# A change to a kernel

A Trainium2 kernel in Tile for eight cores. Each change is traced through the code before it is run; then its result is given, and at the end why.

## The inputs

From the reference program:

~~~python
kernel_name = 'mk_conv_seq_d2_conv_nchw256_44b6dc'
~~~

The reference program's inputs, by name, type and shape, before any split over the cores:

~~~text
x: bfloat16 [4, 256, 56, 56]
L0_conv_w_theta: bfloat16 [128, 256]
L0_conv_b_theta: bfloat16 [128]
L0_conv_w_phi: bfloat16 [128, 256]
L0_conv_b_phi: bfloat16 [128]
L0_conv_w_g: bfloat16 [128, 256]
L0_conv_b_g: bfloat16 [128]
L0_conv_w_rec: bfloat16 [256, 128]
L0_conv_b_rec: bfloat16 [256]
L0_conv_bn_gamma: bfloat16 [256]
L0_conv_bn_beta: bfloat16 [256]
L0_conv_bn_mean: bfloat16 [256]
L0_conv_bn_var: bfloat16 [256]
L1_conv_in_proj_w1: bfloat16 [1024, 256]
L1_conv_conv_w1: bfloat16 [512, 4]
L1_conv_conv_b1: bfloat16 [512]
L1_conv_x_proj_w1: bfloat16 [48, 512]
L1_conv_dt_proj_w1: bfloat16 [512, 16]
L1_conv_dt_proj_b1: bfloat16 [512]
L1_conv_A_log1: bfloat16 [512, 16]
L1_conv_D1: bfloat16 [512]
L1_conv_out_proj_w1: bfloat16 [256, 512]
L1_conv_in_proj_w2: bfloat16 [1024, 256]
L1_conv_conv_w2: bfloat16 [512, 4]
L1_conv_conv_b2: bfloat16 [512]
L1_conv_x_proj_w2: bfloat16 [48, 512]
L1_conv_dt_proj_w2: bfloat16 [512, 16]
L1_conv_dt_proj_b2: bfloat16 [512]
L1_conv_A_log2: bfloat16 [512, 16]
L1_conv_D2: bfloat16 [512]
L1_conv_out_proj_w2: bfloat16 [256, 512]
L1_conv_cat_conv_w: bfloat16 [256, 512]
L1_conv_cat_conv_b: bfloat16 [256]
~~~

## The kernel

This version passes the check below. Parts that the changes do not touch are left out, as marked.

~~~python
import numpy as np
import concourse.bass as bass
import concourse.tile as tile
from concourse import mybir
from concourse.kernels import custom_comms
BF = mybir.dt.bfloat16
F16 = mybir.dt.float16
F32 = mybir.dt.float32
ALU = mybir.AluOpType
AF = mybir.ActivationFunctionType
AX = mybir.AxisListType
T = 14
CH = 392
N = 3136
def input_shard_spec():
    b = ("core_a", "core_b")
    return {
        "x": (b, None, None, None),
        "L0_conv_w_rec": ("hbm", None),
        "L0_conv_b_rec": ("hbm",),
        "L0_conv_bn_gamma": ("hbm",),
        "L0_conv_bn_beta": ("hbm",),
# ... lines 23 to 43 left out
def kernel(tc, ins, outs):
# ... lines 45 to 48 left out
    def dram(name, shape):
        return nc.dram_tensor(name, list(shape), BF)
    zD = dram("zD", (128, N))
    YFP = dram("YFP", (2, 128, N))
    YG = dram("YG", (2, 2, 128, N))
    OD = dram("OD", (128, N))
    OG = dram("OG", (8, 128, N))
    UDm = [dram(f"UDm{i}", (4, 56, 7, 4, 128)) for i in range(2)]
    YDm = [dram(f"YDm{i}", (4, 56, 7, 4, 128)) for i in range(2)]
    DTP = [dram(f"DTP{k}", (4, 8, 4, 32, 4, 56)) for k in range(2)]
# ... lines 59 to 61 left out
    ):
        tab_d = nc.inline_tensor(_tables())
        tab = cst.tile([128, 128 + 7 + 119 + 119], BF, name="tab")
# ... lines 65 to 69 left out
        hA = [ph.tile([128, 2, 512], F32, name=f"hA{k}") for k in range(2)]
        P0 = ph.tile([128, 2, 512], F32, name="P0")
        P1 = ph.tile([128, 2, 512], F32, name="P1")
        hb = [hA[0][:, 0, :], hA[0][:, 1, :], hA[1][:, 0, :]]
        PS = hA[1][:, 1, :]
        ring = [P0, P1, hA[0], hA[1]]
        rn = [0]
        def work():
            rn[0] += 1
            return ring[rn[0] % 4]
        evac_n = [0]
        def evac(o, i):
            evac_n[0] += 1
            if evac_n[0] % 2:
                nc.scalar.copy(o, i)
            else:
                nc.vector.tensor_copy(o, i)
        main = tc.sbuf_pool(name="main", bufs=1)
        mw = main.__enter__()
        ones = mw.tile([1, CH], BF, name="ones392")
        nc.vector.memset(ones[:], 1.0)
        uT = cst.tile([128, 2, 59, 28], BF, name="uT")
        nc.vector.memset(uT[:, :, 0:3, :], 0.0)
        Rt = [mw.tile([128, 8, 224], BF, name=f"R{k}") for k in range(3)]
        Wb = [mw.tile([126, 14, 4, 119], BF, name=f"W{k}") for k in range(2)]
        mt = [[mw.tile([126, 2, 4, 128], BF, name=f"m{c}_{k}") for k in range(2)] for c in range(4)]
# ... lines 96 to 101 left out
        WT = [None, None]
        def weights_load(i):
            n = str(i + 1)
            L = {}
            def wl():
                return mw.tile([128, 1024], BF, name="wl", tag="wl", bufs=3)
            L["wx"] = wl()[:].rearrange("p (b f) -> p b f", b=4)
            wsrc = L1["in_proj_w" + n].rearrange("(b p) f -> p b f", p=128)
            nc.scalar.dma_start(L["wx"], wsrc[:, 0:4])
            L["wz"] = wl()[:].rearrange("p (b f) -> p b f", b=4)
            nc.scalar.dma_start(L["wz"], wsrc[:, 4:8])
            L["wo"] = wl()[:].rearrange("p (b d) -> p b d", b=2)
            nc.scalar.dma_start(L["wo"], L1["out_proj_w" + n].rearrange("(b p) d -> p b d", p=128))
            L["xp"] = mw.tile([48, 512], BF, name="xp")
            nc.scalar.dma_start(L["xp"][:], L1["x_proj_w" + n][:, :])
            L["dtw"] = mw.tile([128, 4, 16], BF, name="dtw")
            nc.scalar.dma_start(L["dtw"][:], L1["dt_proj_w" + n].rearrange("(b p) r -> p b r", p=128))
            L["sm"] = sm = mw.tile([128, 4, 7], BF, name="sm")
            nc.gpsimd.dma_start(sm[:, :, 0:4], L1["conv_w" + n].rearrange("(b p) k -> p b k", p=128))
            L["cbr"] = mw.tile([1, 512], BF, name="cbl")
            nc.gpsimd.dma_start(L["cbr"][:], L1["conv_b" + n][:].unsqueeze(0))
            nc.gpsimd.dma_start(sm[:, :, 6:7], L1["D" + n].rearrange("(b p) -> p b", p=128).unsqueeze(2))
            L["ar"] = ar = mw.tile([128, 32, 16], BF, name="ar")
            nc.gpsimd.memset(ar[:], 0.0)
            al = L1["A_log" + n].rearrange("(i r q) n -> r q i n", r=4, q=4)
            for r in range(4):
                for q in range(4):
                    p0 = 32 * r + q * 7
                    eng = nc.gpsimd
                    eng.dma_start(ar[p0:p0 + 7, :, :], al[r, q].unsqueeze(0).to_broadcast((7, 32, 16)))
            return L
        def weights_gen(i, L, tiles):
            W = {}
            WT[i] = W
            sm = L["sm"]
            W["cbr"] = mw.tile([1, 512], BF, name="cbr", tag="cbr", bufs=2)
            nc.gpsimd.tensor_scalar(W["cbr"][:], L["cbr"][:], 0.5, None, ALU.mult)
            smh = mw.tile([128, 4, 4], BF, name="smh")
            nc.gpsimd.tensor_scalar(smh[:], sm[:, :, 0:4], 0.5, None, ALU.mult)
            W["dD"] = mw.tile([128, 4, 128], BF, name="dD", tag="dD", bufs=2)
            WX = mw.tile([128, 2, 4, 512], BF, name="WX", tag="WX", bufs=1)
            WZ = mw.tile([128, 2, 512], BF, name="WZ", tag="WZ", bufs=1)
            W["X"], W["Z"] = WX, WZ
            ae = mw.tile([128, 32, 16], F32, name="ae")
            nc.scalar.activation(ae[:], L["ar"][:], AF.Exp)
            W["A"] = [None] * 4
            ve = nc.vector if i == 0 else nc.gpsimd
            def mkA(b):
                AS = mw.tile([128, 8, 119], BF, name="AS", tag="AS", bufs=5)
                ve.memset(AS[:], 0.0)
                ve.tensor_tensor(AS[:].rearrange("p d (s n) -> p d s n", n=17)[:, :, :, 0:16],
                                        ae[:, b * 8:b * 8 + 8, :].unsqueeze(2).to_broadcast((128, 8, 7, 16)),
                                        maskA.rearrange("p (s n) -> p s n", n=17)[:, :, 0:16].unsqueeze(1).to_broadcast((128, 8, 7, 16)),
                                        ALU.mult)
                W["A"][b] = AS
            W["mkA"] = mkA
            for b in range(4):
                dg = mw.tile([128, 4, 128], BF, name="dg", tag="dg", bufs=2)
                ve.tensor_tensor(dg[:], ident.unsqueeze(1).to_broadcast((128, 4, 128)),
                                        smh[:, b, :].unsqueeze(2).to_broadcast((128, 4, 128)), ALU.mult)
                for f in range(2):
                    ps = tiles()
                    nc.tensor.matmul(ps, L["wx"][:, b, f * 128:f * 128 + 128],
                                     dg[:].rearrange("p k d -> p (k d)"), start=True, stop=True)
                    evac(WX[:, f, :, b * 128:b * 128 + 128], ps.rearrange("p (k d) -> p k d", k=4))
                    yield
            for f in range(2):
                ps = tiles()
                for b in range(4):
                    nc.tensor.matmul(ps[:, b * 128:b * 128 + 128], L["wz"][:, b, f * 128:f * 128 + 128], ident, start=True, stop=True)
                nc.scalar.mul(WZ[:, f, :], ps, 0.5)
                yield
            ps = tiles()
            for b in range(4):
                nc.tensor.matmul(ps[:, b * 48:b * 48 + 48], L["xp"][:, b * 128:b * 128 + 128], tab[0:48, 0:48], start=True, stop=True)
            XP = mw.tile([128, 4, 48], BF, name="XP", tag="XP", bufs=1)
            evac(XP[:], ps[:, 0:192].rearrange("p (b c) -> p b c", b=4))
            yield
            ps = tiles()
            for b in range(4):
                nc.tensor.matmul(ps[0:16, b * 128:b * 128 + 128], L["dtw"][:, b, :], ident, start=True, stop=True)
            XC = mw.tile([128, 4, 119], BF, name="XC", tag="XC", bufs=1)
            nc.gpsimd.memset(XC[:], 0.0)
            for b in range(4):
                nc.gpsimd.tensor_copy(XC[:, b, :].rearrange("p (s n) -> p s n", n=17)[:, :, 0:16],
                                      XP[:, b, 32:48].unsqueeze(1).to_broadcast((128, 7, 16)))
            DT = mw.tile([17, 512], BF, name="DTW", tag="DTW", bufs=2)
            evac(DT[0:16, :], ps[0:16, :])
            nc.gpsimd.dma_start(DT[16:17, :], L1["dt_proj_b" + str(i + 1)][:].unsqueeze(0))
            W["P"], W["C"], W["DT"] = XP, XC, DT
            yield
            WO = mw.tile([128, 4, 256], BF, name="WO", tag="WO", bufs=2)
# ... lines 194 to 204 left out
        def weights(i):
            for _ in weights_gen(i, WL0, lambda: work()[:, 0, :]):
                pass
            for b in range(4):
                WT[i]["mkA"](b)
            return WT[i]
        WL0 = weights_load(0)
        with tc.sbuf_pool(name="l0", bufs=1) as l0:
            xin = ins["x"].rearrange("b c h w -> (b c) (h w)")
            xk = xin.rearrange("(k p) n -> p k n", p=128)
            xb = l0.tile([128, 2, N], BF, name="xb")
# ... lines 216 to 221 left out
            xo = l0.tile([128, N], BF, name="xo")
            nc.scalar.dma_start(xo[:], xin[bass.ds((pid % 2) * 128, 128), :])
            wpg = l0.tile([128, 2, 256], BF, name="wpg")
            nc.scalar.dma_start(wpg[:, 0, :], L0["w_phi"][:, :])
            nc.scalar.dma_start(wpg[:, 1, :], L0["w_g"][:, :])
            wth = l0.tile([128, 256], BF, name="wth")
            nc.scalar.dma_start(wth[:], L0["w_theta"][:, :])
            wrec = l0.tile([128, 128], BF, name="wrec")
            nc.scalar.dma_start(wrec[:], L0["w_rec"][:, :])
            bpg = l0.tile([1, 256], BF, name="bpg")
            nc.scalar.dma_start(bpg[:, 0:128], L0["b_phi"][:].unsqueeze(0))
            nc.scalar.dma_start(bpg[:, 128:256], L0["b_g"][:].unsqueeze(0))
            vec = l0.tile([128, 6], BF, name="vec")
            for k, nm in enumerate(("bn_var", "bn_gamma", "bn_beta", "bn_mean", "b_rec", "b_theta")):
                nc.scalar.dma_start(vec[:, k:k + 1], L0[nm][:].unsqueeze(1))
            vf = l0.tile([128, 6], F32, name="vf")
            nc.vector.tensor_copy(vf[:], vec[:])
            sd = l0.tile([128, 4], F32, name="sd")
# ... lines 240 to 242 left out
            inv = l0.tile([128, 1], F32, name="inv")
# ... lines 244 to 250 left out
            wpgT = l0.tile([128, 2, 256], BF, name="wpgT")
            nc.vector.tensor_copy(wpgT[:], ps[:, 0, :].rearrange("p (k c) -> p k c", k=2))
            wrecT = l0.tile([128, 128], BF, name="wrecT")
            nc.vector.tensor_copy(wrecT[:], ps[:, 1, 0:128])
            pg = l0.tile([112, 28, 256], BF, name="pg")
# ... lines 256 to 268 left out
            sT = l0.tile([128, 128], BF, name="sT")
# ... lines 270 to 272 left out
            V = l0.tile([128, 128], BF, name="V")
# ... lines 274 to 278 left out
            PT = l0.tile([128, 2, 128], BF, name="PT")
            nc.vector.tensor_copy(PT[:], ps[:, 0, 0:256].rearrange("p (k c) -> p k c", k=2))
            qv = l0.tile([128, 4], F32, name="qv")
# ... lines 282 to 285 left out
            for c in range(4):
# ... lines 287 to 291 left out
                tmp = l0.tile([128, 2, CH], F32, name="tmp", tag="tmp", bufs=2)
                nc.scalar.activation(tmp[:], ps[:, :, 0:CH], AF.Identity, bias=qv[:, 3:4], scale=inv[:])
                zt = l0.tile([128, 2, CH], BF, name="zt", tag="zt", bufs=2)
                sl = slice(c * 2 * CH, (c + 1) * 2 * CH)
                nc.vector.tensor_tensor(zt[:], tmp[:], xo[:, sl].rearrange("p (a b) -> p a b", a=2), ALU.add)
                nc.sync.dma_start(zD[:, sl], zt[:].rearrange("p a b -> p (a b)"))
            WT[0] = weights(0)
            ztok = l0.tile([112, 14, 256], BF, name="ztok")
            nc.sync.dma_start(ztok[:], zD[:, :].flatten().rearrange("(a p f) -> p a f", p=112, f=256))
            for g0 in range(0, 14, 4):
                nb = min(4, 14 - g0)
                ps = work()
                for f in range(2):
                    for b in range(nb):
                        nc.tensor.matmul(ps[:, f, b * 112:b * 112 + 112], ztok[:, g0 + b, f * 128:f * 128 + 128],
                                         tab[0:112, 0:112], start=True, stop=True)
                for f in range(2):
                    evac(uT[:, f, 3:59, g0 * 2:(g0 + nb) * 2], ps[:, f, 0:nb * 112].rearrange("p (s t) -> p t s", t=56))
        units = [(i, c) for i in range(2) for c in range(4)]
        st = {}
        OFF = [0, 3, 7, 10]
        mn = tc.sbuf_pool(name="mn", bufs=1)
        mnp = mn
        mn = mnp.__enter__()
        dtr = mn.tile([17, CH], BF, name="dtr", tag="dtr", bufs=1)
        nc.vector.memset(dtr[:], 1.0)
        pp = [P1[:, 0, :], P1[:, 1, :]]
        pn = [0]
        def ptile():
            pn[0] += 1
            return pp[pn[0] % 2]
        def prep(u):
            i, c = units[u]
            W = WT[i]
            d = st[u] = {}
            xs = mn.tile([128, 4, CH], BF, name="xs", tag="xs", bufs=1)
            zs = mn.tile([128, 4, CH], BF, name="zs", tag="zs", bufs=1)
            XSD = dram(f"XSD{u}", (2, 128, 4, CH))
            d["XSD"] = XSD
            for hb in range(8):
                b = hb % 4
                ps = ptile()[:, 0:CH]
                if hb < 4:
                    nc.tensor.matmul(ps, W["cbr"][:, b * 128:b * 128 + 128], ones[:], start=True, stop=False)
                    for f in range(2):
                        for tap in range(4):
                            nc.tensor.matmul(ps, W["X"][:, f, tap, b * 128:b * 128 + 128],
                                             uT[:, f, c * T + tap:c * T + tap + T, :].rearrange("p t s -> p (t s)"),
                                             start=False, stop=(f == 1 and tap == 3))
                            if tap % 2 == 1 and (f, tap) != (1, 3):
                                yield
                else:
                    for f in range(2):
                        nc.tensor.matmul(ps, W["Z"][:, f, b * 128:b * 128 + 128],
                                         uT[:, f, c * T + 3:c * T + 3 + T, :].rearrange("p t s -> p (t s)"),
                                         start=(f == 0), stop=(f == 1))
                th = mn.tile([128, CH], F32, name="th", tag="th", bufs=2)
                nc.scalar.activation(th[:], ps, AF.Tanh)
                nc.vector.scalar_tensor_tensor((xs if hb < 4 else zs)[:, b, :], th[:], 1.0, ps, ALU.add, ALU.mult)
                yield
            nc.gpsimd.dma_start(XSD[0], xs[:])
            ps = ptile()[0:16, 0:CH]
            for b in range(4):
                nc.tensor.matmul(ps, W["P"][:, b, 0:16], xs[:, b, :], start=(b == 0), stop=(b == 3))
                if b == 1:
                    yield
            nc.scalar.copy(dtr[0:16, :], ps)
            yield
            dt = mn.tile([128, 4, 7, 4, T], BF, name="dt", tag="e3", bufs=2)
            for hh in range(2):
                for k in range(2):
                    b = hh * 2 + k
                    nc.tensor.matmul(P1[:, k, 0:CH], W["DT"][:, b * 128:b * 128 + 128], dtr[:], start=True, stop=True)
                for k in range(2):
                    nc.scalar.activation(dt[:, hh * 2 + k].rearrange("p s g t -> p t (s g)"),
                                         P1[:, k, 0:CH].rearrange("p (t k) -> p t k", t=T), AF.Softplus)
                if hh == 0:
                    yield
            yield
            D = DTP[u % 2]
            for b in range(4):
                for q in range(4):
                    nc.sync.dma_start(D[b].rearrange("i r p q c -> (i r) p q c")[:, q * 7:q * 7 + 7, q, :],
                                        dt[q:128:4, b].rearrange("p s g t -> p s (g t)"))
            uu = mn.tile([128, 4, T, 28], BF, name="uu", tag="e3", bufs=2)
            for b in range(4):
                nc.gpsimd.tensor_tensor(uu[:, b], dt[:, b].rearrange("p s g t -> p t (s g)"),
                                        xs[:, b, :].rearrange("p (t k) -> p t k", t=T), ALU.mult)
            yield
            ps = ptile()[0:119, 0:CH]
            for b in range(4):
                nc.tensor.matmul(ps, W["C"][:, b, :], xs[:, b, :], start=(b == 0), stop=(b == 3))
                if b == 1:
                    yield
            cr = mn.tile([119, CH], BF, name="cr", tag="cr", bufs=1)
            nc.scalar.copy(cr[:], ps)
            d["cr"] = cr
            yield
            ps = ptile()
            for blk in range(4):
                for b in range(4):
                    nc.tensor.matmul(ps[0:98, blk * 32:blk * 32 + 32], xs[:, b, blk * 98:blk * 98 + 98],
                                     W["P"][:, b, 16:48], start=(b == 0), stop=(b == 3))
                if blk == 1:
                    yield
            bcf = mn.tile([98, 4, 32], F32, name="bcf", tag="bcf", bufs=1)
            nc.scalar.copy(bcf[:], ps[0:98, 0:128].rearrange("p (a b) -> p a b", a=4))
            bct = mn.tile([98, 4, 17], BF, name="bct", tag="bct", bufs=1)
            prod = mn.tile([98, 4, 16], F32, name="prod", tag="prod", bufs=1)
            cbs = mn.tile([98, 4, 1], F32, name="cbs", tag="cbs", bufs=1)
            nc.gpsimd.tensor_copy(bct[:, :, 0:16], bcf[:, :, 0:16])
            nc.gpsimd.tensor_tensor(prod[:], bcf[:, :, 0:16], bcf[:, :, 16:32], ALU.mult)
            nc.vector.tensor_reduce(cbs[:], prod[:], AX.X, ALU.add)
            nc.gpsimd.tensor_copy(bct[:, :, 16:17], cbs[:])
            BCD = dram(f"BCD{u}", (CH, 17))
            nc.gpsimd.dma_start(BCD.rearrange("(b p) n -> p b n", p=98), bct[:])
            d["BCD"] = BCD
            yield
            ut = mn.tile([98, 4, 512], BF, name="ut", tag="tk", bufs=1)
            uf = uu[:].rearrange("p b t k -> p b (t k)")
            for blk in range(4):
                ps = ptile()
                for b in range(4):
                    nc.tensor.matmul(ps[0:98, b * 128:b * 128 + 128], uf[:, b, blk * 98:blk * 98 + 98], ident, start=True, stop=True)
                evac2(ut[:, blk, :], ps[0:98])
                yield
            for k in range(4):
                nc.gpsimd.dma_start(UDm[i][k].rearrange("t s g e -> (t s g) e")[c * CH:(c + 1) * CH].rearrange("(b p) e -> p b e", p=98),
                                    ut[:, :, k * 128:k * 128 + 128])
            nc.gpsimd.dma_start(XSD[1], zs[:])
        def evac2(o, i):
            nc.scalar.copy(o, i)
        def wbuild(u):
            d = st[u]
            Wt = Wb[u % 2]
            o = Wt[0:119].rearrange("p t g (s n) -> p t g s n", n=17)
            crv = d["cr"][:].rearrange("p (t s g) -> p t g s", s=7, g=4)
            for g in range(4):
                nc.gpsimd.tensor_tensor(o[:, :, g, :, 16], crv[:, :, g, :],
                                        maskC[0:119].unsqueeze(1).to_broadcast((119, T, 7)), ALU.mult)
            src = d["BCD"].rearrange("(t s g) n -> s t g n", s=7, g=4)
            for s in range(7):
                nc.gpsimd.dma_start(Wt[119 + s:120 + s, :, :, s * 17:s * 17 + 17], src[s:s + 1])
        def rload(u, b):
            R = Rt[(u * 4 + b) % 3]
            st[u]["R", b] = R
            nc.gpsimd.dma_start(R[:], DTP[u % 2][b].rearrange("i r p q c -> (r p) i (q c)"))
        jn = [0]
        JOBS = []
# ... lines 441 to 443 left out
        def job(u, b, J):
            i, c = units[u]
            d = st[u]
            AS = WT[i]["A"][b]
            if J == 0:
                d["a", b] = mn.tile([119, 8, 4, 224], F16, name="a", tag="a", bufs=5)
            a = d["a", b]
            R = d["R", b]
            jp, r0, nr = JOBS[J]
            ps = [P0[:, 0, :], P0[:, 1, :]] if nr == 2 else [PS]
            for sl in range(2):
                for rh in range(nr):
                    r = r0 + rh
                    il = jp * 2 + sl
                    nc.tensor.matmul(ps[rh][0:119, sl * 224:sl * 224 + 224].rearrange("p (g q t) -> p q g t", g=4, q=4),
                                     AS[32 * r:32 * r + 28, il, :],
                                     R[32 * r:32 * r + 28, il, :].rearrange("p (q g t) -> p q g t", q=4, g=4),
                                     start=True, stop=True)
            src = P0[0:119, :, 0:448] if nr == 2 else PS[0:119, 0:448].unsqueeze(1)
            nc.scalar.activation(a[:, jp * 2:jp * 2 + 2, r0:r0 + nr, :].rearrange("p s r x -> p r s x"),
                                 src.rearrange("p r (s x) -> p r s x", s=2), AF.Exp)
        def mtile(i, c, p):
            return mt[c][(p + i) % 2]
        def uin(i, c, p):
            g0, g1 = max(2 * p - 1, 0), min(2 * p + 1, 56)
            s0 = g0 - (2 * p - 1)
            m = mtile(i, c, p)
            nc.sync.dma_start(m[119:126, s0:s0 + g1 - g0].rearrange("p t g e -> p t (g e)"),
                              UDm[i][c, g0:g1].rearrange("t s g e -> s t (g e)"))
        def yout(i, c, p):
            m = mtile(i, c, p)
            nc.sync.dma_start(YDm[i][c, 2 * p - 2:2 * p].rearrange("t s g e -> s t (g e)"),
                              m[16:119:17].rearrange("p t g e -> p t (g e)"))
        def dve(c, k, n):
            i, gt = k // 56, k % 56
            if k and gt == 0:
                m2 = mtile(i - 1, c, 28)[:, 1]
                nc.vector.tensor_copy(m2[0:119], hb[n % 3][0:119, :].rearrange("p (g e) -> p g e", g=4))
                yout(i - 1, c, 28)
            if k == 112:
                return
            p, sl = (gt + 1) // 2, (gt + 1) % 2
            m = mtile(i, c, p)[:, sl]
            if gt == 0:
                nc.gpsimd.memset(m[0:119], 0.0)
                uin(i, c, 0)
                uin(i, c, 1)
                return
            a = st[k // T]["a", c]
            av = a[:].rearrange("p i r (g q t) -> p g (i r) q t", g=4, q=4)[:, :, :, :, k % T]
            nc.vector.tensor_tensor(m[0:119].rearrange("p g (J d) -> p g J d", d=4),
                                    hb[n % 3][0:119, :].rearrange("p (g J d) -> p g J d", g=4, d=4), av, ALU.mult)
            if sl == 1:
                yout(i, c, p)
            elif gt < 55:
                uin(i, c, p + 1)
        def mm(c, k, n):
            i, gt = k // 56, k % 56
            p, sl = (gt + 1) // 2, (gt + 1) % 2
            m = mtile(i, c, p)[:, sl]
            for g in range(4):
                nc.tensor.matmul(hb[n % 3][0:119, g * 128:g * 128 + 128], Wb[(k // T) % 2][:, k % T, g, :], m[:, g, :],
                                 start=True, stop=True)
        items = []
        for K in range(8 * T + 1 + OFF[3]):
            for c in range(4):
                if 0 <= K - OFF[c] <= 8 * T:
                    items.append((c, K - OFF[c]))
        pos = {}
        seq = []
        for c, k in items:
            if k > 0:
                pos[c, k] = len(seq)
                seq.append((c, k))
        done = {}
        mmp = [0]
        def flush(n):
            while mmp[0] < len(seq):
                p = mmp[0]
                c, k = seq[p]
                if p > n + 3 or (c, k - 1) not in done:
                    return
                mm(c, k - 1, p)
                mmp[0] += 1
        def step(c, k):
            n = pos.get((c, k), -1)
            dve(c, k, n)
            done[c, k] = True
            nn[0] = max(nn[0], n)
            flush(nn[0])
        nn = [-1]
        def post(u):
            i, c = units[u]
            d = st[u]
            W = WT[i]
            yt = mn.tile([98, 4, 512], BF, name="yt", tag="tk", bufs=1)
            for k in range(4):
                nc.gpsimd.dma_start(yt[:, :, k * 128:k * 128 + 128],
                                    YDm[i][k].rearrange("t s g e -> (t s g) e")[c * CH:(c + 1) * CH].rearrange("(b p) e -> p b e", p=98))
            rl = [mn.tile([128, 4, CH], BF, name="rl", tag="rl", bufs=2) for _ in range(2)]
            for k in range(2):
                nc.gpsimd.dma_start(rl[k][:], d["XSD"][k])
            yg = mn.tile([128, 4, CH], BF, name="yg", tag="e3", bufs=2)
            yield
            yield
            yield
            for b in range(4):
                ps = ptile()[:, 0:CH]
                nc.tensor.matmul(ps, W["dD"][:, b, :], rl[0][:, b, :], start=True, stop=False)
                for blk in range(4):
                    nc.tensor.matmul(ps[:, blk * 98:blk * 98 + 98], yt[:, blk, b * 128:b * 128 + 128],
                                     tab[0:98, 0:98], start=False, stop=(blk == 3))
                nc.vector.tensor_tensor(yg[:, b, :], ps, rl[1][:, b, :], ALU.mult)
                yield
            yo = mn.tile([112, 4, 256], BF, name="yo", tag="yo", bufs=1)
            for hh in range(2):
                ps = ptile()
                for k in range(2):
                    blk = hh * 2 + k
                    n = 56 if blk == 3 else 112
                    for b in range(4):
                        nc.tensor.matmul(ps[0:n, k * 256:k * 256 + 256], yg[:, b, blk * 112:blk * 112 + n], W["O"][:, b, :],
                                         start=(b == 0), stop=(b == 3))
                    yield
                for k in range(2):
                    blk = hh * 2 + k
                    n = 56 if blk == 3 else 112
                    nc.scalar.copy(yo[0:n, blk, :], ps[0:n, k * 256:k * 256 + 256])
            dst = YFP[i].flatten().rearrange("(s t f) -> t s f", t=56, f=256)
            for blk in range(4):
                n = 2 if blk == 3 else 4
                nc.gpsimd.dma_start(dst[c * T + blk * 4:c * T + blk * 4 + n], yo[0:n * 28, blk, :])
        class Stream:
            def __init__(self):
                self.q = []
                self.acc = 0.0
            def add(self, g, rate):
                self.q.append((g, rate))
            def pull(self):
                if not self.q:
                    self.acc = 0.0
                    return
                self.acc += self.q[0][1]
                while self.q and self.acc >= 1:
                    self.acc -= 1
                    try:
                        next(self.q[0][0])
                    except StopIteration:
                        self.q.pop(0)
            def drain(self):
                for g, _ in self.q:
                    for _ in g:
                        pass
                self.q = []
        def call(*fs):
            for f, *a in fs:
                f(*a)
            yield
        def wstream():
            L = weights_load(1)
            for _ in range(6):
                yield
            for _ in weights_gen(1, L, ptile):
                yield
        S = Stream()
        S.add(prep(0), 1)
        S.drain()
        wbuild(0)
        for b in range(3):
            rload(0, b)
        for J in range(10):
            job(0, 0, J)
        jobs = {}
        def addjobs(u, b, s0, s1):
            for J in range(10):
                jobs.setdefault(s0 + J * (s1 - s0) // 10, []).append((u, b, J))
        for u in range(8):
            z = u * 56
            addjobs(u, 1, z, z + 12)
            addjobs(u, 2, z + 12, z + 28)
            addjobs(u, 3, z + 28, z + 40)
            if u < 7:
                addjobs(u + 1, 0, z + 40, z + 56)
        ET = mybir.EngineType
        man = tc.manual_schedule(engines={ET.Activation})
        man.__enter__()
        for K in range(8 * T + 1 + OFF[3]):
            u, rel = K // T, K % T
            for c in range(4):
                slot = K * 4 + c
                if c == 0 and u < 8:
                    if rel == 0 and u + 1 < 8:
                        S.add(prep(u + 1), 1.2)
                    if rel == 1:
                        rload(u, 3)
                    if u + 1 < 8:
                        if rel == 7:
                            S.drain()
                            rload(u + 1, 0)
                            if u >= 2:
                                S.add(post(u - 2), 0.7)
                            if u == 2:
                                S.add(wstream(), 1.0)
                        if rel == 9:
                            rload(u + 1, 1)
                        if rel == 12:
                            rload(u + 1, 2)
                    elif rel == 0:
                        S.add(post(5), 0.7)
                if c == 0 and u < 7 and rel == 11:
                    wbuild(u + 1)
                if K == 8 * T and c == 0:
                    S.drain()
                    S.add(post(6), 0.7)
                k = K - OFF[c]
                if 0 <= k <= 8 * T:
                    step(c, k)
                for jb in jobs.get(slot, []):
                    if jb[0] == 4 and jb[2] == 0:
                        WT[1]["mkA"](jb[1])
                    job(*jb)
                S.pull()
                if c == 3 and u == 2 and rel == 13:
                    S.drain()
        S.drain()
        S.add(post(7), 1)
        S.drain()
        man.__exit__(None, None, None)
        mnp.__exit__(None, None, None)
        main.__exit__(None, None, None)
        pairs = [[0, 1], [2, 3], [4, 5], [6, 7]]
        custom_comms.collective(tc, "AllGather", ALU.bypass, pairs, [YFP[:, :, :]], [YG[:, :, :, :]])
        with tc.sbuf_pool(name="fin", bufs=1) as fin:
            cw = fin.tile([128, 512], BF, name="cw")
            nc.scalar.dma_start(cw[:], L1["cat_conv_w"][:, :])
            cbb = fin.tile([128, 1], BF, name="cbb")
            nc.scalar.dma_start(cbb[:], L1["cat_conv_b"][:].unsqueeze(1))
            cbf = fin.tile([128, 1], F32, name="cbf")
            nc.vector.tensor_copy(cbf[:], cbb[:])
            ps = work()
            for k in range(4):
                nc.tensor.matmul(ps[:, 0, k * 128:k * 128 + 128], cw[:, k * 128:k * 128 + 128], ident, start=True, stop=True)
            CT = fin.tile([128, 4, 128], BF, name="CT")
            nc.vector.tensor_copy(CT[:], ps[:, 0, :].rearrange("p (k o) -> p k o", k=4))
            zz = fin.tile([128, N], BF, name="zz")
            nc.sync.dma_start(zz[:], zD[:, :])
            ye = fin.tile([128, 2, 2, N], BF, name="ye")
            for hf in range(2):
                for i in range(2):
                    nc.sync.dma_start(ye[:, hf, i, :], YG[hf, i])
            ob = fin.tile([128, N], BF, name="ob")
            for c in range(4):
# ... lines 696 to 708 left out
~~~

## The check

Each version is built for the chip and then run in the instruction-level simulator with its race detector on. The run must end, and the outputs must be finite and agree with the reference within bounds. A version can fail by a data race, a semaphore race, a deadlock, NaN or inf, wrong values, a read of memory that it has not written, or a refusal by the build. The simulator fills memory that was never written with NaN and refuses most reads of bytes that still belong to an earlier tile. Tile gives a tile its slot at its first write; tiles of one tag take their slots in the order in which the code first writes them, while other ready work may be reordered; a deadlock over slots is found when the kernel is built.

## Change 1, to the kernel above

~~~diff
--- before.py
+++ after.py
@@ -156,7 +156,7 @@
                 W["A"][b] = AS
             W["mkA"] = mkA
             for b in range(4):
-                dg = mw.tile([128, 4, 128], BF, name="dg", tag="dg", bufs=2)
+                dg = mw.tile([128, 4, 128], BF, name="dg", tag="dg", bufs=1)
                 ve.tensor_tensor(dg[:], ident.unsqueeze(1).to_broadcast((128, 4, 128)),
                                         smh[:, b, :].unsqueeze(2).to_broadcast((128, 4, 128)), ALU.mult)
                 for f in range(2):
@@ -324,40 +324,56 @@
             i, c = units[u]
             W = WT[i]
             d = st[u] = {}
+            A, B = P1[:, 0, :], P1[:, 1, :]
             xs = mn.tile([128, 4, CH], BF, name="xs", tag="xs", bufs=1)
             zs = mn.tile([128, 4, CH], BF, name="zs", tag="zs", bufs=1)
             XSD = dram(f"XSD{u}", (2, 128, 4, CH))
             d["XSD"] = XSD
-            for hb in range(8):
-                b = hb % 4
-                ps = ptile()[:, 0:CH]
-                if hb < 4:
-                    nc.tensor.matmul(ps, W["cbr"][:, b * 128:b * 128 + 128], ones[:], start=True, stop=False)
-                    for f in range(2):
-                        for tap in range(4):
-                            nc.tensor.matmul(ps, W["X"][:, f, tap, b * 128:b * 128 + 128],
-                                             uT[:, f, c * T + tap:c * T + tap + T, :].rearrange("p t s -> p (t s)"),
-                                             start=False, stop=(f == 1 and tap == 3))
-                            if tap % 2 == 1 and (f, tap) != (1, 3):
-                                yield
-                else:
-                    for f in range(2):
-                        nc.tensor.matmul(ps, W["Z"][:, f, b * 128:b * 128 + 128],
-                                         uT[:, f, c * T + 3:c * T + 3 + T, :].rearrange("p t s -> p (t s)"),
-                                         start=(f == 0), stop=(f == 1))
+            def silu(o, ps):
                 th = mn.tile([128, CH], F32, name="th", tag="th", bufs=2)
                 nc.scalar.activation(th[:], ps, AF.Tanh)
-                nc.vector.scalar_tensor_tensor((xs if hb < 4 else zs)[:, b, :], th[:], 1.0, ps, ALU.add, ALU.mult)
-                yield
+                return lambda: nc.vector.scalar_tensor_tensor(o, th[:], 1.0, ps, ALU.add, ALU.mult)
+            def zt(b, bank):
+                ps = bank[:, 0:CH]
+                for f in range(2):
+                    nc.tensor.matmul(ps, W["Z"][:, f, b * 128:b * 128 + 128],
+                                     uT[:, f, c * T + 3:c * T + 3 + T, :].rearrange("p t s -> p (t s)"),
+                                     start=(f == 0), stop=(f == 1))
+                return silu(zs[:, b, :], ps)
+            later = None
+            for b in range(4):
+                ps = (A, B)[b % 2][:, 0:CH]
+                nc.tensor.matmul(ps, W["cbr"][:, b * 128:b * 128 + 128], ones[:], start=True, stop=False)
+                for f in range(2):
+                    for tap in range(4):
+                        nc.tensor.matmul(ps, W["X"][:, f, tap, b * 128:b * 128 + 128],
+                                         uT[:, f, c * T + tap:c * T + tap + T, :].rearrange("p t s -> p (t s)"),
+                                         start=False, stop=(f == 1 and tap == 3))
+                        if tap % 2 == 1:
+                            yield 1
+                            if later:
+                                later()
+                                later = None
+                later = silu(xs[:, b, :], ps)
+            z0 = zt(0, A)
+            yield 1
+            later()
+            yield 1
+            z0()
+            yield 0
             nc.gpsimd.dma_start(XSD[0], xs[:])
-            ps = ptile()[0:16, 0:CH]
+            ps = B[0:16, 0:CH]
             for b in range(4):
                 nc.tensor.matmul(ps, W["P"][:, b, 0:16], xs[:, b, :], start=(b == 0), stop=(b == 3))
-                if b == 1:
-                    yield
+                if b % 2:
+                    yield 1
             nc.scalar.copy(dtr[0:16, :], ps)
-            yield
+            z1 = zt(1, A)
+            yield 1
+            z1()
+            yield 0
             dt = mn.tile([128, 4, 7, 4, T], BF, name="dt", tag="e3", bufs=2)
+            hold[0] = True
             for hh in range(2):
                 for k in range(2):
                     b = hh * 2 + k
@@ -365,60 +381,77 @@
                 for k in range(2):
                     nc.scalar.activation(dt[:, hh * 2 + k].rearrange("p s g t -> p t (s g)"),
                                          P1[:, k, 0:CH].rearrange("p (t k) -> p t k", t=T), AF.Softplus)
-                if hh == 0:
-                    yield
-            yield
+                yield 1
+                yield 0
+            hold[0] = False
             D = DTP[u % 2]
-            for b in range(4):
+            uu = mn.tile([128, 4, T, 28], BF, name="uu", tag="e3", bufs=2)
+            cr = mn.tile([119, CH], BF, name="cr", tag="cr", bufs=1)
+            d["cr"] = cr
+            def dtd(b):
                 for q in range(4):
-                    nc.sync.dma_start(D[b].rearrange("i r p q c -> (i r) p q c")[:, q * 7:q * 7 + 7, q, :],
-                                        dt[q:128:4, b].rearrange("p s g t -> p s (g t)"))
-            uu = mn.tile([128, 4, T, 28], BF, name="uu", tag="e3", bufs=2)
-            for b in range(4):
+                    (nc.sync if q % 2 else nc.gpsimd).dma_start(
+                        D[b].rearrange("i r p q c -> (i r) p q c")[:, q * 7:q * 7 + 7, q, :],
+                        dt[q:128:4, b].rearrange("p s g t -> p s (g t)"))
+            def um(b):
                 nc.gpsimd.tensor_tensor(uu[:, b], dt[:, b].rearrange("p s g t -> p t (s g)"),
                                         xs[:, b, :].rearrange("p (t k) -> p t k", t=T), ALU.mult)
-            yield
-            ps = ptile()[0:119, 0:CH]
+            ps = B[0:119, 0:CH]
+            dtd(0)
             for b in range(4):
                 nc.tensor.matmul(ps, W["C"][:, b, :], xs[:, b, :], start=(b == 0), stop=(b == 3))
-                if b == 1:
-                    yield
-            cr = mn.tile([119, CH], BF, name="cr", tag="cr", bufs=1)
+                if b % 2:
+                    yield 1
             nc.scalar.copy(cr[:], ps)
-            d["cr"] = cr
-            yield
-            ps = ptile()
+            dtd(1)
+            um(0)
+            ps = A
             for blk in range(4):
                 for b in range(4):
                     nc.tensor.matmul(ps[0:98, blk * 32:blk * 32 + 32], xs[:, b, blk * 98:blk * 98 + 98],
                                      W["P"][:, b, 16:48], start=(b == 0), stop=(b == 3))
-                if blk == 1:
-                    yield
+                if blk % 2:
+                    yield 1
+            um(1)
             bcf = mn.tile([98, 4, 32], F32, name="bcf", tag="bcf", bufs=1)
             nc.scalar.copy(bcf[:], ps[0:98, 0:128].rearrange("p (a b) -> p a b", a=4))
             bct = mn.tile([98, 4, 17], BF, name="bct", tag="bct", bufs=1)
             prod = mn.tile([98, 4, 16], F32, name="prod", tag="prod", bufs=1)
             cbs = mn.tile([98, 4, 1], F32, name="cbs", tag="cbs", bufs=1)
+            z2 = zt(2, B)
+            dtd(2)
+            um(2)
+            yield 1
+            z2()
             nc.gpsimd.tensor_copy(bct[:, :, 0:16], bcf[:, :, 0:16])
             nc.gpsimd.tensor_tensor(prod[:], bcf[:, :, 0:16], bcf[:, :, 16:32], ALU.mult)
+            z3 = zt(3, A)
+            um(3)
+            dtd(3)
+            yield 1
+            z3()
+            yield 0
             nc.vector.tensor_reduce(cbs[:], prod[:], AX.X, ALU.add)
             nc.gpsimd.tensor_copy(bct[:, :, 16:17], cbs[:])
             BCD = dram(f"BCD{u}", (CH, 17))
             nc.gpsimd.dma_start(BCD.rearrange("(b p) n -> p b n", p=98), bct[:])
             d["BCD"] = BCD
-            yield
+            yield 0
             ut = mn.tile([98, 4, 512], BF, name="ut", tag="tk", bufs=1)
             uf = uu[:].rearrange("p b t k -> p b (t k)")
             for blk in range(4):
-                ps = ptile()
+                ps = (B, A)[blk % 2]
                 for b in range(4):
                     nc.tensor.matmul(ps[0:98, b * 128:b * 128 + 128], uf[:, b, blk * 98:blk * 98 + 98], ident, start=True, stop=True)
                 evac2(ut[:, blk, :], ps[0:98])
-                yield
+                yield 1
+                if blk == 1:
+                    yield 0
             for k in range(4):
                 nc.gpsimd.dma_start(UDm[i][k].rearrange("t s g e -> (t s g) e")[c * CH:(c + 1) * CH].rearrange("(b p) e -> p b e", p=98),
                                     ut[:, :, k * 128:k * 128 + 128])
             nc.gpsimd.dma_start(XSD[1], zs[:])
+        hold = [False]
         def evac2(o, i):
             nc.scalar.copy(o, i)
         def wbuild(u):
@@ -501,9 +534,10 @@
             i, gt = k // 56, k % 56
             p, sl = (gt + 1) // 2, (gt + 1) % 2
             m = mtile(i, c, p)[:, sl]
-            for g in range(4):
+            for g in ((0, 1, 2, 3) if not filler[0] else (0, 1, 2, 3, 0, 1)):
                 nc.tensor.matmul(hb[n % 3][0:119, g * 128:g * 128 + 128], Wb[(k // T) % 2][:, k % T, g, :], m[:, g, :],
                                  start=True, stop=True)
+        filler = [False]
         items = []
         for K in range(8 * T + 1 + OFF[3]):
             for c in range(4):
@@ -532,11 +566,11 @@
             nn[0] = max(nn[0], n)
             flush(nn[0])
         nn = [-1]
-        def post(u):
+        def post(u, nwait=0):
             i, c = units[u]
             d = st[u]
             W = WT[i]
-            yt = mn.tile([98, 4, 512], BF, name="yt", tag="tk", bufs=1)
+            yt = mn.tile([98, 4, 512], BF, name="yt", tag="yt", bufs=1)
             for k in range(4):
                 nc.gpsimd.dma_start(yt[:, :, k * 128:k * 128 + 128],
                                     YDm[i][k].rearrange("t s g e -> (t s g) e")[c * CH:(c + 1) * CH].rearrange("(b p) e -> p b e", p=98))
@@ -544,27 +578,30 @@
             for k in range(2):
                 nc.gpsimd.dma_start(rl[k][:], d["XSD"][k])
             yg = mn.tile([128, 4, CH], BF, name="yg", tag="e3", bufs=2)
-            yield
-            yield
-            yield
-            for b in range(4):
-                ps = ptile()[:, 0:CH]
+            for _ in range(nwait):
+                yield 0
+            A, B = P1[:, 0, :], P1[:, 1, :]
+            for b in range(4):
+                ps = (B, A)[b % 2][:, 0:CH]
                 nc.tensor.matmul(ps, W["dD"][:, b, :], rl[0][:, b, :], start=True, stop=False)
                 for blk in range(4):
                     nc.tensor.matmul(ps[:, blk * 98:blk * 98 + 98], yt[:, blk, b * 128:b * 128 + 128],
                                      tab[0:98, 0:98], start=False, stop=(blk == 3))
+                yield 1
                 nc.vector.tensor_tensor(yg[:, b, :], ps, rl[1][:, b, :], ALU.mult)
-                yield
+            yield 0
             yo = mn.tile([112, 4, 256], BF, name="yo", tag="yo", bufs=1)
             for hh in range(2):
-                ps = ptile()
+                ps = (B, A)[hh]
                 for k in range(2):
                     blk = hh * 2 + k
                     n = 56 if blk == 3 else 112
                     for b in range(4):
                         nc.tensor.matmul(ps[0:n, k * 256:k * 256 + 256], yg[:, b, blk * 112:blk * 112 + n], W["O"][:, b, :],
                                          start=(b == 0), stop=(b == 3))
-                    yield
+                        if b == 1:
+                            yield 1
+                    yield 1
                 for k in range(2):
                     blk = hh * 2 + k
                     n = 56 if blk == 3 else 112
@@ -576,22 +613,17 @@
         class Stream:
             def __init__(self):
                 self.q = []
-                self.acc = 0.0
-            def add(self, g, rate):
-                self.q.append((g, rate))
+            def add(self, g, rate=None):
+                self.q.append(g)
             def pull(self):
-                if not self.q:
-                    self.acc = 0.0
-                    return
-                self.acc += self.q[0][1]
-                while self.q and self.acc >= 1:
-                    self.acc -= 1
+                while self.q:
                     try:
-                        next(self.q[0][0])
+                        return next(self.q[0])
                     except StopIteration:
                         self.q.pop(0)
+                return 0
             def drain(self):
-                for g, _ in self.q:
+                for g in self.q:
                     for _ in g:
                         pass
                 self.q = []
@@ -602,9 +634,10 @@
         def wstream():
             L = weights_load(1)
             for _ in range(6):
-                yield
+                yield 0
             for _ in weights_gen(1, L, ptile):
-                yield
+                yield 1
+                yield 0
         S = Stream()
         S.add(prep(0), 1)
         S.drain()
@@ -623,48 +656,51 @@
             addjobs(u, 2, z + 12, z + 28)
             addjobs(u, 3, z + 28, z + 40)
             if u < 7:
-                addjobs(u + 1, 0, z + 40, z + 56)
-        ET = mybir.EngineType
-        man = tc.manual_schedule(engines={ET.Activation})
+                addjobs(u + 1, 0, z + 42, z + 56)
+        man = tc.manual_schedule()
         man.__enter__()
+        pend = []
         for K in range(8 * T + 1 + OFF[3]):
             u, rel = K // T, K % T
             for c in range(4):
                 slot = K * 4 + c
                 if c == 0 and u < 8:
-                    if rel == 0 and u + 1 < 8:
-                        S.add(prep(u + 1), 1.2)
+                    if rel == 0:
+                        if u < 7:
+                            S.add(prep(u + 1))
+                        if u >= 3:
+                            S.add(post(u - 3))
+                        if u == 2:
+                            S.add(wstream())
                     if rel == 1:
                         rload(u, 3)
-                    if u + 1 < 8:
-                        if rel == 7:
-                            S.drain()
+                    if u < 7:
+                        if rel == 9:
                             rload(u + 1, 0)
-                            if u >= 2:
-                                S.add(post(u - 2), 0.7)
-                            if u == 2:
-                                S.add(wstream(), 1.0)
-                        if rel == 9:
+                        if rel == 11:
                             rload(u + 1, 1)
-                        if rel == 12:
+                        if rel == 13:
                             rload(u + 1, 2)
-                    elif rel == 0:
-                        S.add(post(5), 0.7)
-                if c == 0 and u < 7 and rel == 11:
+                if c == 0 and u < 7 and rel == 12:
+                    while "BCD" not in st[u + 1]:
+                        S.pull()
                     wbuild(u + 1)
+                if u == 7 and rel == 6 and c == 0:
+                    S.add(post(5))
                 if K == 8 * T and c == 0:
-                    S.drain()
-                    S.add(post(6), 0.7)
+                    S.add(post(6))
                 k = K - OFF[c]
                 if 0 <= k <= 8 * T:
+                    filler[0] = not pend and not S.q
                     step(c, k)
-                for jb in jobs.get(slot, []):
-                    if jb[0] == 4 and jb[2] == 0:
-                        WT[1]["mkA"](jb[1])
-                    job(*jb)
+                pend += jobs.get(slot, [])
+                if pend and not hold[0]:
+                    for _ in range(2 if len(pend) > 1 else 1):
+                        jb = pend.pop(0)
+                        if jb[0] == 4 and jb[2] == 0:
+                            WT[1]["mkA"](jb[1])
+                        job(*jb)
                 S.pull()
-                if c == 3 and u == 2 and rel == 13:
-                    S.drain()
         S.drain()
         S.add(post(7), 1)
         S.drain()
~~~

### Trace

1. Hunks in order.
 - `dg`: bufs 2 to 1.
 - `prep`: explicit banks A, B of P1; deferred `silu` closures; z blocks interleaved; `dtd`/`um` spread out; `hold`; yields carry 0/1.
 - `mm`: two optional repeat matmuls.
 - `post`: `yt` gets its own tag, three waits go, yields added.
 - `Stream`: the rate goes, one segment per pull.
 - `wstream`: two yields per `weights_gen` yield.
 - Main loop: manual schedule on every engine, no drains at rel 7 and at u=2 rel 13, rload moved to rel 9/11/13, a `while "BCD"` loop before `wbuild`, a `pend` list for jobs.

2. `dg`, bufs=1. Each b writes `dg`, two matmuls read it, and only then does the next b write. It needs one live slot; no cycle.

3. SBUF space. `yt` adds 4·512·2 = 4096 B and `dg` returns 1024 B. Sums from the printed tiles: main about 98416 B, tab and uT 7354 B, mn 106360 B (of which `a` is 71680), together 212130 B. Rounding each tile up to 32 B adds about 254, giving 212384 against about 212,800. It fits by about 400 B, unless the left-out lines hold another tile; those cannot be counted.

4. Does `th` (bufs=2) lock up with deferred reads? In the b loop `later` runs after the next block's first yield, before the next `silu`. At `z0 = zt(0, A)` the b=3 closure is still pending: two live tiles, two slots. Then `later()` and `z0()` free both. z1, z2, z3 each run before the next allocation. The suspicion falls away.

5. Banks A and B. b=3 is in B, z0 in A, P in B after `later()`, z1 in A after `z0()`. The dt pairs use both banks after `z1()`. C is in B, the BC product in A, z2 in B after the `cr` copy, z3 in A after the `bcf` copy. Every reuse is emitted after its last reader, so Tile orders it.

6. Repeat matmuls in `mm` rewrite groups 0 and 1 with `start=True` and the same operands. The Trainium skill's PSUM page says a first matmul clears the bits of the bank and overwrites, leaving other columns' data; groups 2 and 3 are already final. Values are unchanged.

7. `a`, bufs=5, under full manual order. (u+1,0) takes the slot of (u-1,3), last read at K=14u+9, c=3, slot z+39; its first job is now at z+42. (u,1) at z, (u,2) at z+12 against a last read at z+9, (u,3) at z+28 against z+26. No writer precedes a reader it must wait for.

8. Counting the stream. `prep` yields 16 (x blocks), 3 (z0), 2 (P), 2 (z1), 4 (dt) = 27, so `dtd(0)` is in segment 28. C gives 2, BC 2, z2 1, z3 2: 34, so BCD is set in segment 35. One more, then 5 for `ut`: 40 yields, and the `UDm` stores are in segment 41. `post` yields 4+1+8 = 13. The printed `weights_gen` yields at least 8+2+1+1 = 12 times, so `wstream` yields at least 6+24 = 30. Lines 194 to 204 can only add to it.

9. First trips, u=0 and 1: one pull per slot, 56 per unit. Segment 28 of `prep(u+1)` is at pull 28, before rload at rel 9 (36 pulls done). Segment 41 is at pull 41. Both are in time.

10. u=2: the queue is `prep(3)`, then `wstream`. `prep(3)` gives 40 yields; pulls 41 to 56 give 16 of `wstream`'s 30. The removed line `if c == 3 and u == 2 and rel == 13: S.drain()` used to finish it here. At least 14 yields carry into u=3.

11. u=3: `prep(4)` segment n runs at pull 14+n, so `dtd(0)` is at pull 42. But `rload(u + 1, 0)` at rel 9 is emitted after 36 pulls. Does anything hold it? The `while "BCD"` loop sits at rel 12 only, and the old `S.drain()` before this rload is gone. So `R` for (4,0) is read from `DTP[0][0]`, which still holds unit 2's dt. Tile orders by emission, so the later store waits behind this read. These are finite but wrong values.

12. u=3's end. At rel 12, 48 pulls give segment 34, the loop pulls once more, and slots 48 to 55 give segments 36 to 40, then segment 41 falling through to `post(0)`, which gets 3 of its 13 yields. Ten carry over.

13. u=4: `prep(5)` segment n is at pull 10+n. `dtd(0)` is at pull 38, again after the rload at 36. The `UDm` stores of unit 5 (frames 14 to 27 of i=1) are at pull 51, slot 50 of the unit. Who reads frame 14 first? For c=0, k=67: gt=11, p=6, sl=0, so `dve` calls `uin(i, c, p + 1)` with p=7: g0=13, g1=15, frames 13 and 14. This is K=67, rel 11, slot 44. The loop at rel 12 is later, and it waits for BCD, not for the `UDm` stores.

14. So the DMA into `m[119:126, ...]` reads `UDm[1][0, 14]` before any write to those bytes. In units without backlog the stores come at slot 40, before slot 44, so the margin was four slots. Unwritten memory is NaN; `mm` contracts rows 119 to 125 through `Wb`, whose u rows carry B and C·B, so these bytes feed `hb`, then the state, `yout`, `post` and the output. Their effect persists through later steps, since `dve` multiplies the state by `a`.

15. u=5: about 7 yields of `post(1)` carry over, and segment 41 lands at pull 48, again after slot 44. Extra yields in the left-out lines make u=3 and u=4 later still.

16. Forecast. Space and slots look sound, and emission orders every bank reuse. The stale `DTP` read in u=3 comes earlier but is finite and would show only in the final comparison; the unwritten `UDm` read in u=4 is fixed by the emission order on every schedule and brings NaN. A NaN should be the first thing reported, with an uninitialised-read report as the near alternative.

Verdict before the run: it produces NaN or inf (chance of passing: 5 in 100).

### Result

The version produced NaN or inf.

~~~text
concourse.bass_interp.WorkerFailure: Worker process crashed during simulation: 1 (exit code 1), 2 (exit code 1), 3 (exit code 1), 4 (exit code 1), 5 (exit code 1), 6 (exit code 1), 7 (exit code 1), 8 (exit code 1)
Worker 1 raised bass_rust.NonfiniteError: UDm1 has 3584 nan elements, 50%
(The other workers' errors are in this exception's `raised`, and on stderr.)
~~~

## Trying a fix

Step 13 names the read: `uin` for p=7 loads frames 13 and 14, 7168 elements of `UDm1`, of which frame 14's 3584 are unwritten, the printed 50%. Step 10's deleted drain set it off; restoring it empties `wstream` before unit 3, which also cures step 11's stale `DTP` read.

~~~diff
--- before.py
+++ after.py
@@ -702,4 +702,6 @@
                         job(*jb)
                 S.pull()
+                if c == 3 and u == 2 and rel == 13:
+                    S.drain()
         S.drain()
         S.add(post(7), 1)
~~~

Units 3 to 6 now start with an empty queue. `prep` emits `dtd(0)` at pull 28, before the first rload after 36 pulls, and the `UDm` stores at pull 41, before slot 44. The following `post` ends by pull 54 of 56, so no backlog returns. Tile order is unchanged, so slots should hold. The risk is a race or value fault in the all-engine manual order that the NaN hid. Chance of passing: 86 in 100.

The patched version passed the check.

The pass bears out that the missing order lay in the backlog. The patch is a cure: emptying `wstream` at the end of u=2 puts the stores before their readers in every later unit. It takes back one removed drain and gives up the spread of at least 14 `wstream` yields over u=3. Pulling before each `rload` until the `dtd` stores it reads are emitted, and before `step` at rel 11 until the `UDm` stores are, should also mend it. The stale `DTP` read was not tested alone, and the patched version was not run on a chip.

## Why change 1 failed

The deciding rule comes from the code: a Python generator emits its stores only when pulled, and Tile keeps the emission order of accesses to the same bytes. Before the change, `S.drain()` at rel 7 finished `prep(u + 1)` before these reads, and the drain at u=2 kept `wstream` out of u=3.

On a chip the harm is real: the scan would consume whatever DRAM held in place of frame 14, since rows 119 to 125 feed `mm`.

The trace in hindsight. Steps 12 and 13 decided it, on the counts of steps 8 and 10. One sentence is false, the last of step 15: extra yields in the left-out lines delay u=3 but not u=4. The `BCD` loop at rel 12 of u=3 pulls to segment 35 whatever the backlog, eight pulls follow, and ten yields of `post(0)` carry over in every case. The forecast does not rest on that sentence. The first result settles the NaN and a read across two units; the values downstream of `UDm1` were not reached, as the run stopped at `UDm1` itself. The second fault, `rload` reading stale `DTP` in steps 11 and 13, was not run to a comparison; the patched version lacks it, because `prep(u + 1)` starts each unit from an empty queue. Steps 3, 8 and 10 depended in part on left-out lines; step 8 took a lower bound, which suffices.

To carry over. When a change drops drains from a generator-fed stream, add up the carried-over pulls unit by unit and compare the emission slot of each DRAM store with that of its first reader, at the unit boundaries too. A wait on one product of the generator does not cover a later one.
